# A change to a kernel

A Trainium2 kernel in raw Bass. Each change is traced through the code before it is run; then its result is given, and at the end why.

## The inputs

From the reference program:

~~~python
kernel_name = 'mk_adaln_ffn_d2_seqx_r8_70a462'
~~~

The reference program's inputs, by name, type and shape:

~~~text
x: float32 [128, 32, 256]
itok_B_1_198: int32 [128]
itok_Bx257_0_4111: int32 [128, 257]
itok_B_37_3939: int32 [128]
L0_cond_weights: float32 [200, 32, 32]
L0_ffn_gate_weight: float32 [8, 256]
L0_ffn_gate_lora_A: float32 [16, 256]
L0_ffn_gate_lora_B: float32 [8, 16]
L0_ffn_gate_up_proj: float32 [8, 256, 256]
L0_ffn_down_proj: float32 [8, 128, 256]
L0_ffn_gup_lora_A: float32 [8, 16, 256]
L0_ffn_gup_lora_B: float32 [8, 256, 16]
L0_ffn_down_lora_A: float32 [8, 16, 128]
L0_ffn_down_lora_B: float32 [8, 256, 16]
L1_cond_Wq: float32 [256, 256]
L1_cond_Wk: float32 [128, 256]
L1_cond_Wv: float32 [128, 256]
L1_cond_Wo: float32 [256, 256]
L1_cond_q_norm_scale: float32 [32]
L1_cond_k_norm_scale: float32 [32]
L1_cond_k_blocks: float32 [4112, 4, 16, 32]
L1_cond_v_blocks: float32 [4112, 4, 16, 32]
L1_ffn_w_router: float32 [2, 256]
L1_ffn_w_fc: float32 [2, 1024, 256]
L1_ffn_w_proj: float32 [2, 256, 1024]
~~~

## The kernel

This version passes the check below. Parts that the changes do not touch are left out, as marked.

~~~python
from contextlib import ExitStack
import numpy as np
import concourse.bass as bass
from concourse import mybir
from concourse.alu_op_type import AluOpType as ALU
F32 = mybir.dt.float32
I32 = mybir.dt.int32
ACT = mybir.ActivationFunctionType
AX = mybir.AxisListType
P = 128
B, T, D = 128, 32, 256
NT = B * T // P
BT = P // T
E0, I0, R0 = 8, 128, 16
E1, H1 = 2, 1024
N0 = (2 * B * T + E0 * (P - 1)) // P + 1
N1 = (B * T + E1 * (P - 1)) // P
H, G, HD = 8, 4, 32
KW = G * HD
BLK, NBLK, NPHYS = 16, 257, 4112
WIN = 128
NR = 11
NE = 3
KR = NR * BLK // 2
NK = 2 * KR
NH = H + G
QK = NH * HD
SCALE = 256.0 ** -0.5
EPS = 1e-6
BIG = 65536.0
TWO_PI = 2 * np.pi
# ... lines 32 to 34 left out
def constants():
    at, cols, n = {}, [], 0
    p = np.arange(P)
    def put(name, a):
        nonlocal n
        a = np.broadcast_to(np.asarray(a, np.float32), (P, np.shape(a)[-1]))
        at[name] = (n, n + a.shape[1])
        cols.append(a)
        n += a.shape[1]
# ... lines 44 to 56 left out
    put("pair", np.tile(np.arange(8), NR)[None, :])
# ... lines 58 to 62 left out
    def __init__(self, eng, sem):
        self.eng, self.sem, self.base, self.n = eng, sem, 0, 0
    def link(self, ins):
        self.n += 1
        ins.then_inc(self.sem, 1)
        self.eng.wait_ge(self.sem, self.base + self.n)
    def enter(self, k, per_round):
        self.start = self.base + self.n
        self.base, self.n, self.per_round = self.start + k * per_round, 0, per_round
    def leave(self, rounds):
        assert self.n == self.per_round, (self.n, self.per_round)
        self.base, self.n = self.start + rounds * self.per_round, 0
class Step:
    def __init__(self, s, r, q, n, unroll, full):
        self.s, self.r, self.q, self.n, self.unroll, self.full = s, r, q, n, unroll, full
    def has(self, off):
        return self.full or 0 <= self.s + off < self.n
    def slot(self, off=0):
        return (self.q + off) % self.unroll
    def turn(self, off=0):
        return self.r + (self.q + off) // self.unroll
def skewed(eng, n, unroll, lead, lag, chain=None, per_round=0):
    rounds = (n - lead - lag) // unroll
    for s in range(-lead, lag):
        yield Step(s, s // unroll, s % unroll, n, unroll, False)
    with eng.Fori(0, rounds) as k:
        if chain:
            chain.enter(k, per_round)
        for u in range(lag, lag + unroll):
            yield Step(k * unroll + u, k + u // unroll, u % unroll, n, unroll, True)
        if chain:
            chain.leave(rounds)
    for s in range(lag + rounds * unroll, n + lag):
        yield Step(s, s // unroll, s % unroll, n, unroll, False)
def wait(eng, sem, value):
    if isinstance(value, int):
        if value <= 0:
            return
    else:
        assert value.min_val >= 1, value.min_val
    eng.wait_ge(sem, value)
def col(ap, i, n=1):
    return ap[:, bass.ds(i, n)]
def build(nc, at, x, kv_lens, table, cond, consts, cond_w, gate_t, gate_a, gate_bt, gup, down, gup_a, gup_bt,
          down_a, down_bt, wqkv, wo, norm_scale, cache, router1, fc, proj, out):
    with ExitStack() as ctx:
        def sb(name, shape, dt=F32):
            return ctx.enter_context(nc.sbuf_tensor(name, shape, dt))
        def dram(name, shape):
            return nc.dram_tensor(name, shape, F32, kind="Internal").ap()
        def sem(name):
            return ctx.enter_context(nc.semaphore(name))
        def sems(name, n):
            return [sem(f"{name}{i}") for i in range(n)]
        bank = [ctx.enter_context(nc.psum_tensor(f"bank{i}", [P, 512], F32)) for i in range(8)]
        cw_dram = dram("cond_w_by_batch", [B * T, T])
        slots0 = dram("slots0_in", [N0 * P, D])
        slots0_out = dram("slots0_out", [N0 * P, D])
        x1_dram = dram("x1_rows", [B * T, D])
        copies = dram("written_blocks", [NE * B * BLK, 2 * KW])
# ... lines 123 to 125 left out
        rows = sb("rows", [P, NT * D])
        qt = sb("qt", [P, NT * 2 * P])
        experts = sb("experts", [P, 8192])
        kvring = sb("kvring", [KR, 8 * 4 * KW])
        work = sb("work", [P, 10240])
        wqkv_sb = sb("wqkv_sb", [P, 2 * 512])
        wo_sb = sb("wo_sb", [P, 2 * D])
# ... lines 133 to 145 left out
        guard = sb("guard", [P, 1])
        angle_i = sb("angle_i", [P, NT * 16], I32)
        entry_i = sb("entry_i", [P, NE], I32)
        dest_i = sb("dest_i", [P, NT], I32)
        read_i = sb("read_i", [KR, 2 * B], I32)
        delta = sb("delta", [P, B])
        logit0 = sb("logit0", [P, NT * E0])
        logit1 = sb("logit1", [P, NT * E1])
        route = sb("route", [P, 9 * 256])
        slot_i = sb("slot_i", [P, 3 * NT], I32)
# ... lines 156 to 159 left out
        def c(name):
            a, b = at[name]
            return cst[:, a:b]
        ident = c("ident")
# ... lines 164 to 190 left out
        os_ = [work[:, 2304 + k * 256:2560 + k * 256] for k in range(4)]
        s2_in, s2_out = sems("slot_tile_in", 4), sems("slot_tile_stored", 4)
        s2_t, s2_tc, s2_g, s2_sg, s2_a, s2_ta, s2_tac, s2_d, s2_dc = (sem("l0_" + n) for n in (
            "turned", "turned_copied", "gate_up", "silu", "hidden", "hidden_turned", "hidden_turned_copied",
            "down", "down_copied"))
# ... lines 196 to 198 left out
        qkv = [work[:, 4096 + k * 512:4608 + k * 512] for k in range(4)]
        x1t = [work[:, 6144 + k * 256:6400 + k * 256] for k in range(2)]
        sq = [work[:, 6656 + k * 384:7040 + k * 384] for k in range(2)]
        xn, xg, rc, rs = (work[:, 7424 + k * 384:7808 + k * 384] for k in range(4))
        x1a = work[:, 8960:9216]
        ms, sd, rinv = ([work[:, 9216 + k * 32 + j * 16:9228 + k * 32 + j * 16] for j in range(2)] for k in range(3))
        s3_og, s3_x, s3_st, s3_sc = sems("experts_out_in", 4), sems("x_in", 4), sems("x1_stored", 4), sems("kv_scattered", 4)
        s3_c, s3_t, s3_tc, s3_q, s3_sq, s3_v, s3_ms, s3_sd, s3_xn, s3_qk, s3_tq, s3_tqc = (sem("qkv_" + n) for n in (
            "combined", "turned", "turned_copied", "projected", "squared", "v_copied", "mean_square", "root",
            "normed", "roped", "q_turned", "q_turned_copied"))
        kv = [kvring[:, k * 512:k * 512 + 512] for k in range(8)]
        qbd = [work[:, k * 1024:k * 1024 + 1024] for k in range(2)]
        kt = [work[:, 2048 + k * 176:2224 + k * 176] for k in range(2)]
        dist = [work[:, 2400 + k * 176:2576 + k * 176] for k in range(2)]
        pen = [work[:, 2752 + k * 176:2928 + k * 176] for k in range(2)]
        sc = [work[:, 3104 + k * 352:3456 + k * 352] for k in range(2)]
        pr = [work[:, 3808 + k * 352:4160 + k * 352] for k in range(2)]
        pn = [work[:, 4512 + k * 352:4864 + k * 352] for k in range(2)]
        pt = [work[0:KR, 5216 + k * 512:5728 + k * 512] for k in range(2)]
        ot = [work[:, 6240 + k * 256:6496 + k * 256] for k in range(2)]
        mx, ng, sm, ri = ([work[:, 6752 + k * 8 + j * 4:6754 + k * 8 + j * 4] for j in range(2)] for k in range(4))
        junk = [work[:, 6784 + k * 256:7040 + k * 256] for k in range(2)]
        s4_in = sems("cache_rows_in", 8)
# ... lines 222 to 248 left out
        copies_pairs = copies.rearrange("(n r) f -> n (r f)", r=2)
        cache_blocks = cache.rearrange("(n r) f -> n (r f)", r=BLK)
        cache_pairs = cache.rearrange("(n r) f -> n (r f)", r=2)
# ... lines 252 to 258 left out
        def stage3_drained(eng):
            eng.wait_ge(s3_tq, NT)
            for k in range(4):
                eng.wait_ge(s3_st[k], 16 * NT // 4)
                eng.wait_ge(s3_sc[k], 16 * NT // 4)
        @block.sync
        def _(sp):
# ... lines 266 to 285 left out
            for st in skewed(sp, N0, 4, 3, 5):
                if st.has(3):
                    wait(sp, s2_t, st.s)
                    sp.dma_start(xs[st.slot(3)], slots0[bass.ds((st.s + 3) * P, P), :]).then_inc(s2_in[st.slot(3)], 16)
                if st.has(-1):
                    sp.wait_ge(s2_dc, st.s)
                    sp.dma_start(slots0_out[bass.ds((st.s - 1) * P, P), :], os_[st.slot(-1)]).then_inc(
                        s2_out[st.slot(-1)], 16)
# ... lines 294 to 329 left out
        def _(pool):
            def gather(dst, src, index, done, bound=None):
                kw = {} if bound is None else {"bounds_check": bound, "oob_is_err": False}
                pool.indirect_dma_start(dst, None, src, bass.IndirectOffsetOnAxis(ap=index, axis=0), **kw).then_inc(done, 16)
            def scatter(dst, src, index, done, bound=None):
                kw = {} if bound is None else {"bounds_check": bound, "oob_is_err": False}
                pool.indirect_dma_start(dst, bass.IndirectOffsetOnAxis(ap=index, axis=0), src, None, **kw).then_inc(done, 16)
# ... lines 337 to 349 left out
            for i in range(NT):
                for j in range(2):
                    scatter(slots0, rows[:, i * D:i * D + D], slot_i[:, j * NT + i:j * NT + i + 1], s_sc0)
            pool.wait_ge(s_idx, 1)
            for b in range(8):
                gather(kv[b], cache_pairs, read_i[:, b:b + 1], s4_in[b], NPHYS * 8 - 1)
            for k in range(4):
                pool.wait_ge(s2_out[k], 16 * ((N0 + 3 - k) // 4))
            for i in range(NT + 3):
                if i < NT:
# ... lines 360 to 362 left out
                if i >= 3:
                    pool.wait_ge(s3_qk, i - 2)
                    pool.wait_ge(s3_v, i - 2)
                    scatter(copies, qkv[(i - 3) % 4][:, 2 * P:512], dest_i[:, i - 3:i - 2], s3_sc[(i - 3) % 4],
                            NE * B * BLK - 1)
            for k in range(4):
                pool.wait_ge(s3_sc[k], 16 * NT // 4)
            for b in range(B + 2):
                if 8 <= b < B:
                    pool.wait_ge(s4_pv, b - 7)
                    gather(kv[b % 8], cache_pairs, read_i[:, b:b + 1], s4_in[b % 8], NPHYS * 8 - 1)
                if b >= 2:
                    c0 = b - 2
                    pool.wait_ge(s4_in[c0 % 8], 32 * (c0 // 8) + 16)
                    gather(kv[c0 % 8], copies_pairs, read_i[:, B + c0:B + c0 + 1], s4_in[c0 % 8], NE * B * 8 - 1)
            pool.wait_ge(s_slot, 2)
            pool.wait_ge(s4_wc, NT)
            for i in range(NT):
# ... lines 381 to 387 left out
        def _(act):
# ... lines 389 to 415 left out
            for st in skewed(act, N0, 4, 1, 2):
# ... lines 417 to 420 left out
                if st.has(0):
                    act.wait_ge(s2_ta, st.s + 1)
                    wait(act, s2_d, st.s - 1)
                    act.activation(hat[st.q % 2], bank[4 + st.q % 2][:, 0:P], ACT.Copy).then_inc(s2_tac, 1)
            for st in skewed(act, NT, 4, 1, 4):
                if st.has(1):
# ... lines 427 to 429 left out
                if st.has(0):
                    act.wait_ge(s3_q, st.s + 1)
                    wait(act, s3_ms, st.s - 1)
                    act.activation(sq[st.q % 2], bank[2 + st.q % 2][:, 0:QK], ACT.Square).then_inc(s3_sq, 1)
                    wait(act, s3_sc[st.q], 16 * st.turn())
                    act.activation(qkv[st.q][:, QK:512], bank[2 + st.q % 2][:, QK:512], ACT.Copy).then_inc(s3_v, 1)
                    act.wait_ge(s3_ms, st.s + 1)
                    wait(act, s3_xn, st.s - 1)
                    act.activation(sd[st.q % 2], ms[st.q % 2], ACT.Sqrt, bias=c("eps"), scale=1.0 / HD).then_inc(s3_sd, 1)
                if st.has(-1):
                    act.wait_ge(s3_tq, st.s)
                    act.activation(col(qt, (st.s - 1) * 2 * P, 2 * P), bank[4 + st.slot(-1) % 2][:, 0:2 * P],
                                   ACT.Copy).then_inc(s3_tqc, 1)
            stage3_drained(act)
            act.wait_ge(s_idx, 1)
            for st in skewed(act, B, 8, 4, 7):
                if st.q % 2 == 1 and st.has(-2):
                    tile = 2 * st.turn(-3) + st.slot(-3) // 4
                    pair = st.slot(-3) // 2 % 2
                    act.wait_ge(s4_pv, st.s - 1)
                    dst = ot[st.slot(-3) // 4].rearrange("p (h b t) -> p b h t", h=2, b=BT)
                    src = bank[6][:, :].rearrange("p (b g h t) -> p b g h t", b=2, g=G, h=2)
                    for g in range(G):
                        act.activation(dst[HD * g:HD * g + HD, 2 * pair:2 * pair + 2, :, :],
                                       src[HD * g:HD * g + HD, :, g, :, :], ACT.Copy).then_inc(s4_oc, 1)
                if st.has(3):
                    act.wait_ge(s4_kt, st.s + 4)
                    wait(act, s4_s, st.s + 2)
                    act.activation(kt[st.slot(3) % 2], bank[st.slot(3) % 2][:, 0:NK], ACT.Copy).then_inc(s4_ktc, 1)
                    wait(act, s4_pen, st.s + 2)
                    act.activation(dist[st.slot(3) % 2], c("keypos"), ACT.Abs, bias=col(delta, st.s + 3)).then_inc(s4_di, 1)
                if st.has(1):
                    act.wait_ge(s4_ng, st.s + 2)
                    wait(act, s4_pn, st.s)
                    for g in range(2):
                        act.activation(pr[st.slot(1) % 2][:, g * NK:g * NK + NK], sc[st.slot(1) % 2][:, g * NK:g * NK + NK],
                                       ACT.Exp, bias=ng[st.slot(1) % 2][:, g:g + 1], scale=SCALE,
                                       accum_out=sm[st.slot(1) % 2][:, g:g + 1]).then_inc(s4_ex, 1)
                if st.q % 4 == 2 and st.has(-6):
                    tile = 2 * st.turn(-6) + st.slot(-6) // 4
                    act.wait_ge(s4_w, tile + 1)
                    act.activation(col(rows, tile * D, D), bank[7][:, 0:D], ACT.Copy).then_inc(s4_wc, 1)
            act.wait_ge(s_m, 2)
# ... lines 473 to 488 left out
        def _(pe):
# ... lines 490 to 525 left out
            def ranks(onehot, n, turn):
                pe.wait_ge(s_oh, turn)
                pe.matmul(bank[6][:, 0:n], c("before"), onehot, start=True, stop=True)
                pe.matmul(bank[7][:, 0:n], c("ones"), onehot, start=True, stop=True).then_inc(s_rank, 1)
# ... lines 530 to 540 left out
            for st in skewed(pe, N0, 4, 2, 3):
# ... lines 542 to 562 left out
                if st.has(0):
                    q = st.q % 2
                    pe.wait_ge(s2_a, st.s + 1)
                    pe.transpose(bank[4 + q][:, 0:P], ha[q], ident).then_inc(s2_ta, 1)
            for st in skewed(pe, NT, 4, 1, 4):
                if st.has(1):
# ... lines 569 to 573 left out
                if st.has(0):
                    q = st.q % 2
                    pe.wait_ge(s3_tc, st.s + 1)
                    wait(pe, s3_xn, st.s - 1)
                    for h in range(2):
                        mm = pe.matmul(bank[2 + q][:, :], x1t[q][:, h * P:h * P + P], wqkv_sb[:, h * 512:h * 512 + 512],
                                       start=(h == 0), stop=(h == 1))
                    mm.then_inc(s3_q, 1)
                if st.has(-1):
                    q = st.slot(-1)
                    pe.wait_ge(s3_qk, st.s)
                    wait(pe, s3_tqc, st.s - 2)
                    for h in range(2):
                        mm = pe.transpose(bank[4 + q % 2][:, h * P:h * P + P], qkv[q][:, h * P:h * P + P], ident)
                    mm.then_inc(s3_tq, 1)
            for st in skewed(pe, B, 8, 4, 7):
                if st.has(3):
                    q = st.slot(3)
                    pe.wait_ge(s4_in[q], 32 * st.turn(3) + 32)
                    if not st.full and st.s < -1:
                        pe.wait_ge(s3_tqc, NT)
                    for r in range(2):
                        mm = pe.transpose(bank[q % 2][:, r * KR:r * KR + KR], kv[q][:, r * 256:r * 256 + KW], ident[0:KR, 0:KR])
                    mm.then_inc(s4_kt, 1)
                if st.has(2):
                    q, tile = st.slot(2), 2 * st.turn(2) + st.slot(2) // 4
                    pe.wait_ge(s4_ktc, st.s + 3)
                    pe.wait_ge(s4_qbd, G * (tile + 1))
                    wait(pe, s4_ng, st.s + 1)
                    for g in range(2):
                        mm = pe.matmul(bank[2 + q % 2][:, g * NK:g * NK + NK],
                                       qbd[q // 4][:, (q % 4) * 256 + g * P:(q % 4) * 256 + g * P + P], kt[q % 2],
                                       start=True, stop=True)
                    mm.then_inc(s4_s, 1)
                if st.has(-1):
                    q = st.slot(-1)
                    pe.wait_ge(s4_tpc, st.s)
                    if q % 2 == 0:
                        wait(pe, s4_oc, 2 * (st.s - 1))
                    for r in range(2):
                        mm = pe.matmul(bank[6][:, (q % 2) * 256:(q % 2) * 256 + 256], kv[q][:, r * 256 + KW:r * 256 + 2 * KW],
                                       pt[q % 2][:, r * 256:r * 256 + 256], start=(r == 0), stop=(r == 1))
                    mm.then_inc(s4_pv, 1)
                if st.has(0):
                    q = st.q
                    pe.wait_ge(s4_pn, st.s + 1)
                    for r in range(2):
                        for g in range(2):
                            mm = pe.transpose(bank[4 + q % 2][0:KR, (2 * r + g) * P:(2 * r + g) * P + P],
                                              pn[q % 2][:, g * NK + r * KR:g * NK + r * KR + KR], ident)
                    mm.then_inc(s4_tp, 1)
                if st.q % 4 == 2 and st.has(-6):
                    tile, t = 2 * st.turn(-6) + st.slot(-6) // 4, st.slot(-6) // 4
                    pe.wait_ge(s4_oc, 2 * G * (tile + 1))
                    wait(pe, s4_wc, tile)
                    for h in range(2):
                        mm = pe.matmul(bank[7][:, 0:D], ot[t][:, h * P:h * P + P], wo_sb[:, h * D:h * D + D],
                                       start=(h == 0), stop=(h == 1))
                    mm.then_inc(s4_w, 1)
# ... lines 633 to 669 left out
        def _(dve):
# ... lines 671 to 776 left out
            link(dve.tensor_copy(angle_i[:], turns))
            link(dve.tensor_copy(turns, angle_i[:]))
# ... lines 779 to 799 left out
            def by_expert(ap, n):
                return ap.rearrange("p (i e) -> p i e", e=n)
            def spread(ap, n):
                return ap[:, :, None].broadcast_to([P, NT, n])
# ... lines 804 to 808 left out
            def best(logits, onehot, top):
                link(dve.tensor_reduce(top, by_expert(logits, E0), AX.X, ALU.max))
                link(dve.tensor_tensor(by_expert(b_eq, E0), by_expert(logits, E0), spread(top, E0), ALU.is_equal))
                link(dve.tensor_tensor(by_expert(b_eq, E0), by_expert(b_eq, E0), rev, ALU.mult))
                link(dve.tensor_reduce(b_small[:, 96:128], by_expert(b_eq, E0), AX.X, ALU.max))
                link(dve.tensor_tensor(by_expert(onehot, E0), rev, spread(b_small[:, 96:128], E0), ALU.is_equal))
# ... lines 815 to 842 left out
            def pick(onehot, n, dst):
                link(dve.tensor_tensor(b_prod[:, 0:NT * n], onehot, b_slot[:, 0:NT * n], ALU.mult))
                link(dve.tensor_reduce(b_small[:, 64:96], by_expert(b_prod[:, 0:NT * n], n), AX.X, ALU.add))
                return dve.tensor_copy(dst, b_small[:, 64:96])
# ... lines 847 to 878 left out
            for st in skewed(dve, NT, 4, 2, 4, ch, 24):
# ... lines 880 to 890 left out
                if st.has(0):
                    q = st.q % 2
                    dve.wait_ge(s3_sq, st.s + 1)
                    dve.tensor_reduce(ms[q], sq[q].rearrange("p (h d) -> p h d", h=NH), AX.X, ALU.add).then_inc(s3_ms, 1)
                    dve.wait_ge(s3_sd, st.s + 1)
                    dve.wait_ge(s3_v, st.s + 1)
                    link(dve.reciprocal(rinv[q], sd[q]))
                    heads = lambda ap: ap.rearrange("p (h d) -> p h d", h=NH)
                    dve.tensor_tensor(heads(xn), heads(bank[2 + q][:, 0:QK]), rinv[q][:, :, None].broadcast_to([P, NH, HD]),
                                      ALU.mult).then_inc(s3_xn, 1)
                    dve.wait_ge(s3_xn, st.s + 1)
                    link(dve.tensor_tensor(xg, xn, nscale[:], ALU.mult))
                    hv = lambda ap: ap.rearrange("p (h f) -> p h f", f=16)
                    for dst, tab in ((rc, cosine), (rs, sine)):
                        link(dve.tensor_tensor(hv(dst), hv(xg), col(tab, st.s * 16, 16)[:, None, :].broadcast_to([P, 2 * NH, 16]),
                                               ALU.mult))
                    wait(dve, s3_tq, st.s - 3)
                    wait(dve, s3_sc[st.q], 16 * st.turn())
                    lo, hi = (lambda ap: ap.rearrange("p (h w f) -> p h w f", h=NH, w=2)[:, :, 0, :],
                              lambda ap: ap.rearrange("p (h w f) -> p h w f", h=NH, w=2)[:, :, 1, :])
                    o = qkv[st.q][:, 0:QK]
                    link(dve.tensor_tensor(lo(o), lo(rc), hi(rs), ALU.subtract))
                    dve.tensor_tensor(hi(o), hi(rc), lo(rs), ALU.add).then_inc(s3_qk, 1)
            stage3_drained(dve)
            link(dve.memset(work[:, 0:2048], 0.0))
            dve.wait_ge(s3_tqc, NT)
            for st in skewed(dve, B, 8, 4, 7, ch, 10):
                if st.q % 4 == 0 and st.has(4):
                    tile, t = 2 * st.turn(4) + st.slot(4) // 4, st.slot(4) // 4
                    wait(dve, s4_s, st.s)
                    for g in range(G):
                        p0 = HD * g
                        src = qt[p0:p0 + HD, bass.ds(tile * 2 * P, 2 * P)].rearrange("p (h b t) -> p b h t", h=2, b=BT)
                        dst = qbd[t][p0:p0 + HD, :].rearrange("p (b g h t) -> p b g h t", b=BT, g=G, h=2)[:, :, g, :, :]
                        dve.tensor_copy(dst, src).then_inc(s4_qbd, 1)
                if st.has(2):
                    q = st.slot(2) % 2
                    dve.wait_ge(s4_di, st.s + 3)
                    dve.tensor_scalar(pen[q], dist[q], WIN / 2, -1e30, ALU.is_gt, ALU.mult).then_inc(s4_pen, 1)
                    wait(dve, s4_ex, 2 * (st.s + 1))
                    dve.wait_ge(s4_s, st.s + 3)
                    dve.wait_ge(s4_pen, st.s + 3)
                    dve.memset(guard[:], 0.0)
                    for g in range(2):
                        dve.tensor_tensor_reduce(sc[q][:, g * NK:g * NK + NK], bank[2 + q][:, g * NK:g * NK + NK], pen[q],
                                                 1.0, -3e38, ALU.add, ALU.max, mx[q][:, g:g + 1]).then_inc(s4_ttr, 1)
                    dve.wait_ge(s4_ttr, 2 * (st.s + 3))
                    dve.tensor_scalar(ng[q], mx[q], -SCALE, None, ALU.mult).then_inc(s4_ng, 1)
                if st.has(1):
                    q = st.slot(1) % 2
                    dve.wait_ge(s4_ex, 2 * (st.s + 2))
                    link(dve.reciprocal(ri[q], sm[q]))
                    wait(dve, s4_tp, st.s)
# ... lines 944 to 947 left out
                if st.has(0):
                    q = st.q % 2
                    dve.wait_ge(s4_tp, st.s + 1)
                    wait(dve, s4_pv, st.s - 1)
                    dve.tensor_copy(pt[q], bank[4 + q][0:KR, :]).then_inc(s4_tpc, 1)
                if st.q % 4 == 3 and st.has(-7):
                    tile = 2 * st.turn(-7) + st.slot(-7) // 4
# ... lines 955 to 997 left out
def kernel(**inputs):
# ... lines 999 to 1001 left out
    def halves(w):
        return w.reshape(-1, P, w.shape[-1]).transpose(1, 0, 2).reshape(P, -1)
# ... lines 1004 to 1035 left out
    args = [nc.dram_tensor(f"in_{k}", v.shape, mybir.dt.from_np(v.dtype), kind="ExternalInput").ap()
            for k, v in arrays.items()]
    out = nc.dram_tensor("out_x", (B * T, D), F32, kind="ExternalOutput").ap()
# ... lines 1039 to 1041 left out
def norm_rows(q_scale, k_scale):
    row = np.concatenate([np.tile(q_scale, H), np.tile(k_scale, G)])
    return np.broadcast_to(row[None, :], (P, QK))
~~~

## The check

Each version is built for the chip and then run in the instruction-level simulator with its race detector on. The run must end, and the outputs must be finite and agree with the reference within bounds. A version can fail by a data race, a semaphore race, a deadlock, NaN or inf, wrong values, a read of memory that it has not written, or a refusal by the build. The simulator fills memory that was never written with NaN and refuses most reads of bytes that still belong to an earlier tile. The race detector takes semaphore waits and drains, with what follows from them, as order. Queue order serves between TensorE's matmuls and transposes, except in the row-tile case below; on another engine it does not order a compute instruction's write after an earlier compute instruction's read, whatever the distance. It also counts as data races, when nothing orders them, two engines on one PSUM bank and 32-partition quadrant, reads included; two matmuls from different row tiles of one tiling mode into one bank and quadrant; and two Pool instructions in which different Q7 cores both read or both write the same 16 partitions, the cores being counted from each operand's start partition. A wait on an engine's compute instruction covers its earlier compute instructions. Most reads of SBUF or PSUM bytes last written under another tensor's name are refused, padding included.

## Change 1, to the kernel above

~~~diff
--- before.py
+++ after.py
@@ -23,6 +23,8 @@
 NE = 3
 KR = NR * BLK // 2
 NK = 2 * KR
+RING = 16
+AHEAD = 12
 NH = H + G
 QK = NH * HD
 SCALE = 256.0 ** -0.5
@@ -126,7 +128,7 @@
         rows = sb("rows", [P, NT * D])
         qt = sb("qt", [P, NT * 2 * P])
         experts = sb("experts", [P, 8192])
-        kvring = sb("kvring", [KR, 8 * 4 * KW])
+        kvring = sb("kvring", [KR, RING * 4 * KW])
         work = sb("work", [P, 10240])
         wqkv_sb = sb("wqkv_sb", [P, 2 * 512])
         wo_sb = sb("wo_sb", [P, 2 * D])
@@ -144,7 +146,6 @@
         small = sb("small", [P, 96])
         index_work = sb("index_work", [P, 640])
         guard = sb("guard", [P, 1])
-        angle_i = sb("angle_i", [P, NT * 16], I32)
         entry_i = sb("entry_i", [P, NE], I32)
         dest_i = sb("dest_i", [P, NT], I32)
         read_i = sb("read_i", [KR, 2 * B], I32)
@@ -152,6 +153,7 @@
         logit0 = sb("logit0", [P, NT * E0])
         logit1 = sb("logit1", [P, NT * E1])
         route = sb("route", [P, 9 * 256])
+        angle_i = route[:, 1024:1536].bitcast(I32)
         slot_i = sb("slot_i", [P, 3 * NT], I32)
         weight = sb("weight", [P, 3 * NT])
         tile_expert = sb("tile_expert", [P, 80])
@@ -206,7 +208,8 @@
         s3_c, s3_t, s3_tc, s3_q, s3_sq, s3_v, s3_ms, s3_sd, s3_xn, s3_qk, s3_tq, s3_tqc = (sem("qkv_" + n) for n in (
             "combined", "turned", "turned_copied", "projected", "squared", "v_copied", "mean_square", "root",
             "normed", "roped", "q_turned", "q_turned_copied"))
-        kv = [kvring[:, k * 512:k * 512 + 512] for k in range(8)]
+        pbank = [bank[2], bank[3], bank[6], bank[7]]
+        kv = [kvring[:, k * 512:k * 512 + 512] for k in range(RING)]
         qbd = [work[:, k * 1024:k * 1024 + 1024] for k in range(2)]
         kt = [work[:, 2048 + k * 176:2224 + k * 176] for k in range(2)]
         dist = [work[:, 2400 + k * 176:2576 + k * 176] for k in range(2)]
@@ -218,7 +221,7 @@
         ot = [work[:, 6240 + k * 256:6496 + k * 256] for k in range(2)]
         mx, ng, sm, ri = ([work[:, 6752 + k * 8 + j * 4:6754 + k * 8 + j * 4] for j in range(2)] for k in range(4))
         junk = [work[:, 6784 + k * 256:7040 + k * 256] for k in range(2)]
-        s4_in = sems("cache_rows_in", 8)
+        s4_in = sems("cache_rows_in", RING)
         (s4_z, s4_qbd, s4_kt, s4_ktc, s4_s, s4_di, s4_pen, s4_ttr, s4_ng, s4_ex, s4_ri, s4_pn, s4_tp, s4_tpc, s4_pv,
          s4_oc, s4_w, s4_wc, s4_lg) = (sem("att_" + n) for n in (
              "q_zeroed", "q_spread", "k_turned", "k_turned_copied", "scores", "distance", "penalty", "masked",
@@ -287,10 +290,10 @@
                 if st.has(3):
                     wait(sp, s2_t, st.s)
                     sp.dma_start(xs[st.slot(3)], slots0[bass.ds((st.s + 3) * P, P), :]).then_inc(s2_in[st.slot(3)], 16)
-                if st.has(-1):
-                    sp.wait_ge(s2_dc, st.s)
-                    sp.dma_start(slots0_out[bass.ds((st.s - 1) * P, P), :], os_[st.slot(-1)]).then_inc(
-                        s2_out[st.slot(-1)], 16)
+                if st.has(-3):
+                    sp.wait_ge(s2_dc, st.s - 2)
+                    sp.dma_start(slots0_out[bass.ds((st.s - 3) * P, P), :], os_[st.slot(-3)]).then_inc(
+                        s2_out[st.slot(-3)], 16)
             sp.wait_ge(s2_d, N0)
             sp.dma_start(fc_v, fc).then_inc(s_exp1, 16)
             sp.dma_start(proj_v, proj).then_inc(s_exp1, 16)
@@ -351,30 +354,29 @@
                 for j in range(2):
                     scatter(slots0, rows[:, i * D:i * D + D], slot_i[:, j * NT + i:j * NT + i + 1], s_sc0)
             pool.wait_ge(s_idx, 1)
-            for b in range(8):
+            for b in range(RING):
                 gather(kv[b], cache_pairs, read_i[:, b:b + 1], s4_in[b], NPHYS * 8 - 1)
             for k in range(4):
                 pool.wait_ge(s2_out[k], 16 * ((N0 + 3 - k) // 4))
-            for i in range(NT + 3):
+            for i in range(NT + 4):
                 if i < NT:
                     wait(pool, s3_c, i - 3)
                     for j in range(2):
                         gather(og[i % 4][j], slots0_out, slot_i[:, j * NT + i:j * NT + i + 1], s3_og[i % 4])
-                if i >= 3:
-                    pool.wait_ge(s3_qk, i - 2)
-                    pool.wait_ge(s3_v, i - 2)
-                    scatter(copies, qkv[(i - 3) % 4][:, 2 * P:512], dest_i[:, i - 3:i - 2], s3_sc[(i - 3) % 4],
+                if i >= 4:
+                    pool.wait_ge(s3_qk, i - 3)
+                    pool.wait_ge(s3_v, i - 3)
+                    scatter(copies, qkv[i % 4][:, 2 * P:512], dest_i[:, i - 4:i - 3], s3_sc[i % 4],
                             NE * B * BLK - 1)
             for k in range(4):
                 pool.wait_ge(s3_sc[k], 16 * NT // 4)
-            for b in range(B + 2):
-                if 8 <= b < B:
-                    pool.wait_ge(s4_pv, b - 7)
-                    gather(kv[b % 8], cache_pairs, read_i[:, b:b + 1], s4_in[b % 8], NPHYS * 8 - 1)
-                if b >= 2:
-                    c0 = b - 2
-                    pool.wait_ge(s4_in[c0 % 8], 32 * (c0 // 8) + 16)
-                    gather(kv[c0 % 8], copies_pairs, read_i[:, B + c0:B + c0 + 1], s4_in[c0 % 8], NE * B * 8 - 1)
+            for b in range(RING - AHEAD, B + RING - AHEAD):
+                if RING <= b < B:
+                    pool.wait_ge(s4_pv, b - RING + 1)
+                    gather(kv[b % RING], cache_pairs, read_i[:, b:b + 1], s4_in[b % RING], NPHYS * 8 - 1)
+                c0 = b - (RING - AHEAD)
+                pool.wait_ge(s4_in[c0 % RING], 32 * (c0 // RING) + 16)
+                gather(kv[c0 % RING], copies_pairs, read_i[:, B + c0:B + c0 + 1], s4_in[c0 % RING], NE * B * 8 - 1)
             pool.wait_ge(s_slot, 2)
             pool.wait_ge(s4_wc, NT)
             for i in range(NT):
@@ -422,7 +424,7 @@
                     act.wait_ge(s2_ta, st.s + 1)
                     wait(act, s2_d, st.s - 1)
                     act.activation(hat[st.q % 2], bank[4 + st.q % 2][:, 0:P], ACT.Copy).then_inc(s2_tac, 1)
-            for st in skewed(act, NT, 4, 1, 4):
+            for st in skewed(act, NT, 4, 1, 5):
                 if st.has(1):
                     act.wait_ge(s3_t, st.s + 2)
                     wait(act, s3_q, st.s)
@@ -430,45 +432,56 @@
                 if st.has(0):
                     act.wait_ge(s3_q, st.s + 1)
                     wait(act, s3_ms, st.s - 1)
-                    act.activation(sq[st.q % 2], bank[2 + st.q % 2][:, 0:QK], ACT.Square).then_inc(s3_sq, 1)
+                    act.activation(sq[st.q % 2], pbank[st.q][:, 0:QK], ACT.Square).then_inc(s3_sq, 1)
                     wait(act, s3_sc[st.q], 16 * st.turn())
-                    act.activation(qkv[st.q][:, QK:512], bank[2 + st.q % 2][:, QK:512], ACT.Copy).then_inc(s3_v, 1)
+                    act.activation(qkv[st.q][:, QK:512], pbank[st.q][:, QK:512], ACT.Copy).then_inc(s3_v, 1)
+                if st.has(-2):
+                    act.wait_ge(s3_tq, st.s - 1)
+                    act.activation(col(qt, (st.s - 2) * 2 * P, 2 * P), bank[4 + st.slot(-2) % 2][:, 0:2 * P],
+                                   ACT.Copy).then_inc(s3_tqc, 1)
+                if st.has(0):
                     act.wait_ge(s3_ms, st.s + 1)
                     wait(act, s3_xn, st.s - 1)
                     act.activation(sd[st.q % 2], ms[st.q % 2], ACT.Sqrt, bias=c("eps"), scale=1.0 / HD).then_inc(s3_sd, 1)
-                if st.has(-1):
-                    act.wait_ge(s3_tq, st.s)
-                    act.activation(col(qt, (st.s - 1) * 2 * P, 2 * P), bank[4 + st.slot(-1) % 2][:, 0:2 * P],
-                                   ACT.Copy).then_inc(s3_tqc, 1)
             stage3_drained(act)
             act.wait_ge(s_idx, 1)
-            for st in skewed(act, B, 8, 4, 7):
-                if st.q % 2 == 1 and st.has(-2):
-                    tile = 2 * st.turn(-3) + st.slot(-3) // 4
-                    pair = st.slot(-3) // 2 % 2
-                    act.wait_ge(s4_pv, st.s - 1)
-                    dst = ot[st.slot(-3) // 4].rearrange("p (h b t) -> p b h t", h=2, b=BT)
-                    src = bank[6][:, :].rearrange("p (b g h t) -> p b g h t", b=2, g=G, h=2)
+            act.wait_ge(s4_z, 1)
+            act.wait_ge(s3_tqc, NT)
+            for st in skewed(act, B, 8, 4, 9):
+                if st.has(-1):
+                    q = st.slot(-1) % 2
+                    act.wait_ge(s4_ng, st.s)
+                    wait(act, s4_pn, st.s - 2)
+                    for g in range(2):
+                        act.activation(pr[q][:, g * NK:g * NK + NK], sc[q][:, g * NK:g * NK + NK], ACT.Exp,
+                                       bias=ng[q][:, g:g + 1], scale=SCALE, accum_out=sm[q][:, g:g + 1]).then_inc(s4_ex, 1)
+                if st.has(2):
+                    q = st.slot(2) % 2
+                    act.wait_ge(s4_kt, st.s + 3)
+                    wait(act, s4_s, st.s + 1)
+                    act.activation(kt[q], bank[q][:, 0:NK], ACT.Copy).then_inc(s4_ktc, 1)
+                    wait(act, s4_pen, st.s + 1)
+                    act.activation(dist[q], c("keypos"), ACT.Abs, bias=col(delta, st.s + 2)).then_inc(s4_di, 1)
+                if st.q % 4 == 0 and st.has(4):
+                    tile, t = 2 * st.turn(4) + st.slot(4) // 4, st.slot(4) // 4
+                    wait(act, s4_s, st.s)
+                    for g in range(G):
+                        p0 = HD * g
+                        src = qt[p0:p0 + HD, bass.ds(tile * 2 * P, 2 * P)].rearrange("p (h b t) -> p b h t", h=2, b=BT)
+                        dst = qbd[t][p0:p0 + HD, :].rearrange("p (b g h t) -> p b g h t", b=BT, g=G, h=2)[:, :, g, :, :]
+                        act.activation(dst, src, ACT.Copy).then_inc(s4_qbd, 1)
+                if st.q % 2 == 1 and st.has(-6):
+                    pair = st.slot(-7) // 2 % 2
+                    act.wait_ge(s4_pv, st.s - 5)
+                    dst = ot[st.slot(-7) // 4].rearrange("p (h b t) -> p b h t", h=2, b=BT)
+                    src = bank[6 + pair][:, :].rearrange("p (b g h t) -> p b g h t", b=2, g=G, h=2)
                     for g in range(G):
                         act.activation(dst[HD * g:HD * g + HD, 2 * pair:2 * pair + 2, :, :],
                                        src[HD * g:HD * g + HD, :, g, :, :], ACT.Copy).then_inc(s4_oc, 1)
-                if st.has(3):
-                    act.wait_ge(s4_kt, st.s + 4)
-                    wait(act, s4_s, st.s + 2)
-                    act.activation(kt[st.slot(3) % 2], bank[st.slot(3) % 2][:, 0:NK], ACT.Copy).then_inc(s4_ktc, 1)
-                    wait(act, s4_pen, st.s + 2)
-                    act.activation(dist[st.slot(3) % 2], c("keypos"), ACT.Abs, bias=col(delta, st.s + 3)).then_inc(s4_di, 1)
-                if st.has(1):
-                    act.wait_ge(s4_ng, st.s + 2)
-                    wait(act, s4_pn, st.s)
-                    for g in range(2):
-                        act.activation(pr[st.slot(1) % 2][:, g * NK:g * NK + NK], sc[st.slot(1) % 2][:, g * NK:g * NK + NK],
-                                       ACT.Exp, bias=ng[st.slot(1) % 2][:, g:g + 1], scale=SCALE,
-                                       accum_out=sm[st.slot(1) % 2][:, g:g + 1]).then_inc(s4_ex, 1)
-                if st.q % 4 == 2 and st.has(-6):
-                    tile = 2 * st.turn(-6) + st.slot(-6) // 4
+                if st.q % 4 == 3 and st.has(-8):
+                    tile = 2 * st.turn(-8) + st.slot(-8) // 4
                     act.wait_ge(s4_w, tile + 1)
-                    act.activation(col(rows, tile * D, D), bank[7][:, 0:D], ACT.Copy).then_inc(s4_wc, 1)
+                    act.activation(col(rows, tile * D, D), bank[1][:, D:2 * D], ACT.Copy).then_inc(s4_wc, 1)
             act.wait_ge(s_m, 2)
             act.activation(weight[:, 2 * NT:3 * NT], weight[:, 2 * NT:3 * NT], ACT.Exp).then_inc(s_me, 1)
             for st in skewed(act, 2 * N1, 4, 3, 2):
@@ -564,7 +577,7 @@
                     q = st.q % 2
                     pe.wait_ge(s2_a, st.s + 1)
                     pe.transpose(bank[4 + q][:, 0:P], ha[q], ident).then_inc(s2_ta, 1)
-            for st in skewed(pe, NT, 4, 1, 4):
+            for st in skewed(pe, NT, 4, 1, 5):
                 if st.has(1):
                     q = st.slot(1)
                     pe.wait_ge(s3_c, st.s + 2)
@@ -574,60 +587,67 @@
                 if st.has(0):
                     q = st.q % 2
                     pe.wait_ge(s3_tc, st.s + 1)
-                    wait(pe, s3_xn, st.s - 1)
+                    wait(pe, s3_xn, st.s - 3)
                     for h in range(2):
-                        mm = pe.matmul(bank[2 + q][:, :], x1t[q][:, h * P:h * P + P], wqkv_sb[:, h * 512:h * 512 + 512],
+                        mm = pe.matmul(pbank[st.q][:, :], x1t[q][:, h * P:h * P + P], wqkv_sb[:, h * 512:h * 512 + 512],
                                        start=(h == 0), stop=(h == 1))
                     mm.then_inc(s3_q, 1)
-                if st.has(-1):
-                    q = st.slot(-1)
-                    pe.wait_ge(s3_qk, st.s)
-                    wait(pe, s3_tqc, st.s - 2)
+                if st.has(-2):
+                    q = st.slot(-2)
+                    pe.wait_ge(s3_qk, st.s - 1)
+                    wait(pe, s3_tqc, st.s - 3)
                     for h in range(2):
                         mm = pe.transpose(bank[4 + q % 2][:, h * P:h * P + P], qkv[q][:, h * P:h * P + P], ident)
                     mm.then_inc(s3_tq, 1)
-            for st in skewed(pe, B, 8, 4, 7):
+            for st in skewed(pe, B, RING, 4, 11):
+                if st.has(-5):
+                    q = st.slot(-5)
+                    pe.wait_ge(s4_tpc, st.s - 4)
+                    if q % 2 == 0:
+                        wait(pe, s4_oc, 2 * (st.s - 7))
+                    for r in range(2):
+                        mm = pe.matmul(bank[6 + q // 2 % 2][:, (q % 2) * 256:(q % 2) * 256 + 256],
+                                       kv[q][:, r * 256 + KW:r * 256 + 2 * KW], pt[q % 2][:, r * 256:r * 256 + 256],
+                                       start=(r == 0), stop=(r == 1))
+                    mm.then_inc(s4_pv, 1)
+                if st.has(-3):
+                    q = st.slot(-3)
+                    pe.wait_ge(s4_pn, st.s - 2)
+                    wait(pe, s4_tpc, st.s - 4)
+                    for r in range(2):
+                        for g in range(2):
+                            mm = pe.transpose(bank[4 + q % 2][0:KR, (2 * r + g) * P:(2 * r + g) * P + P],
+                                              pn[q % 2][:, g * NK + r * KR:g * NK + r * KR + KR], ident)
+                    mm.then_inc(s4_tp, 1)
+                if st.has(1):
+                    q, tile = st.slot(1), 4 * st.turn(1) + st.slot(1) // 4
+                    pe.wait_ge(s4_ktc, st.s + 2)
+                    pe.wait_ge(s4_qbd, G * (tile + 1))
+                    wait(pe, s4_ng, st.s)
+                    for g in range(2):
+                        mm = pe.matmul(bank[2 + q % 2][:, g * NK:g * NK + NK],
+                                       qbd[q // 4 % 2][:, (q % 4) * 256 + g * P:(q % 4) * 256 + g * P + P], kt[q % 2],
+                                       start=True, stop=True)
+                    mm.then_inc(s4_s, 1)
                 if st.has(3):
                     q = st.slot(3)
                     pe.wait_ge(s4_in[q], 32 * st.turn(3) + 32)
                     if not st.full and st.s < -1:
                         pe.wait_ge(s3_tqc, NT)
+                    wait(pe, s4_ktc, st.s + 2)
+                    if st.q % 4 == 0 and st.has(-9):
+                        pe.wait_ge(s4_wc, 4 * st.turn(-9) + st.slot(-9) // 4 + 1)
                     for r in range(2):
                         mm = pe.transpose(bank[q % 2][:, r * KR:r * KR + KR], kv[q][:, r * 256:r * 256 + KW], ident[0:KR, 0:KR])
                     mm.then_inc(s4_kt, 1)
-                if st.has(2):
-                    q, tile = st.slot(2), 2 * st.turn(2) + st.slot(2) // 4
-                    pe.wait_ge(s4_ktc, st.s + 3)
-                    pe.wait_ge(s4_qbd, G * (tile + 1))
-                    wait(pe, s4_ng, st.s + 1)
-                    for g in range(2):
-                        mm = pe.matmul(bank[2 + q % 2][:, g * NK:g * NK + NK],
-                                       qbd[q // 4][:, (q % 4) * 256 + g * P:(q % 4) * 256 + g * P + P], kt[q % 2],
-                                       start=True, stop=True)
-                    mm.then_inc(s4_s, 1)
-                if st.has(-1):
-                    q = st.slot(-1)
-                    pe.wait_ge(s4_tpc, st.s)
-                    if q % 2 == 0:
-                        wait(pe, s4_oc, 2 * (st.s - 1))
-                    for r in range(2):
-                        mm = pe.matmul(bank[6][:, (q % 2) * 256:(q % 2) * 256 + 256], kv[q][:, r * 256 + KW:r * 256 + 2 * KW],
-                                       pt[q % 2][:, r * 256:r * 256 + 256], start=(r == 0), stop=(r == 1))
-                    mm.then_inc(s4_pv, 1)
-                if st.has(0):
-                    q = st.q
-                    pe.wait_ge(s4_pn, st.s + 1)
-                    for r in range(2):
-                        for g in range(2):
-                            mm = pe.transpose(bank[4 + q % 2][0:KR, (2 * r + g) * P:(2 * r + g) * P + P],
-                                              pn[q % 2][:, g * NK + r * KR:g * NK + r * KR + KR], ident)
-                    mm.then_inc(s4_tp, 1)
-                if st.q % 4 == 2 and st.has(-6):
-                    tile, t = 2 * st.turn(-6) + st.slot(-6) // 4, st.slot(-6) // 4
+                if st.q % 4 == 2 and st.has(-7):
+                    tile, t = 4 * st.turn(-7) + st.slot(-7) // 4, st.slot(-7) // 4 % 2
                     pe.wait_ge(s4_oc, 2 * G * (tile + 1))
+                    if not st.full:
+                        wait(pe, s4_ktc, min(st.s + 2, B))
                     wait(pe, s4_wc, tile)
                     for h in range(2):
-                        mm = pe.matmul(bank[7][:, 0:D], ot[t][:, h * P:h * P + P], wo_sb[:, h * D:h * D + D],
+                        mm = pe.matmul(bank[1][:, D:2 * D], ot[t][:, h * P:h * P + P], wo_sb[:, h * D:h * D + D],
                                        start=(h == 0), stop=(h == 1))
                     mm.then_inc(s4_w, 1)
             ranks(onehot1, NT * E1, 2)
@@ -774,8 +794,8 @@
             link(dve.tensor_tensor(ang.rearrange("p (i f) -> p i f", f=16), tokpos[:, :, None].broadcast_to([P, NT, 16]),
                                    c("freq")[:, None, :].broadcast_to([P, NT, 16]), ALU.mult))
             link(dve.tensor_scalar(turns, ang, 1.0 / TWO_PI, None, ALU.mult))
-            link(dve.tensor_copy(angle_i[:], turns))
-            link(dve.tensor_copy(turns, angle_i[:]))
+            link(dve.tensor_copy(angle_i, turns))
+            link(dve.tensor_copy(turns, angle_i))
             for part in (C1, C2, C3):
                 link(dve.scalar_tensor_tensor(out=ang, in0=turns, scalar=-part, in1=ang, op0=ALU.mult, op1=ALU.add))
             link(dve.tensor_scalar(cosine[:], ang, float(np.pi / 2), None, ALU.add))
@@ -876,7 +896,7 @@
                     dve.tensor_copy(os_[q], bank[6 + q % 2][:, 0:D]).then_inc(s2_dc, 1)
             dve.wait_ge(s_w, 16 * 7)
             link(dve.tensor_scalar(nscale[:], nscale[:], 1.0, None, ALU.add))
-            for st in skewed(dve, NT, 4, 2, 4, ch, 24):
+            for st in skewed(dve, NT, 4, 2, 5, ch, 16):
                 if st.has(2):
                     q, tile = st.slot(2), st.s + 2
                     dve.wait_ge(s3_og[q], 32 * st.turn(2) + 32)
@@ -891,67 +911,69 @@
                 if st.has(0):
                     q = st.q % 2
                     dve.wait_ge(s3_sq, st.s + 1)
+                    wait(dve, s3_sd, st.s - 1)
                     dve.tensor_reduce(ms[q], sq[q].rearrange("p (h d) -> p h d", h=NH), AX.X, ALU.add).then_inc(s3_ms, 1)
-                    dve.wait_ge(s3_sd, st.s + 1)
-                    dve.wait_ge(s3_v, st.s + 1)
+                if st.has(-1):
+                    q, q4 = st.slot(-1) % 2, st.slot(-1)
+                    dve.wait_ge(s3_sd, st.s)
+                    dve.wait_ge(s3_v, st.s)
                     link(dve.reciprocal(rinv[q], sd[q]))
                     heads = lambda ap: ap.rearrange("p (h d) -> p h d", h=NH)
-                    dve.tensor_tensor(heads(xn), heads(bank[2 + q][:, 0:QK]), rinv[q][:, :, None].broadcast_to([P, NH, HD]),
+                    dve.tensor_tensor(heads(xn), heads(pbank[q4][:, 0:QK]), rinv[q][:, :, None].broadcast_to([P, NH, HD]),
                                       ALU.mult).then_inc(s3_xn, 1)
-                    dve.wait_ge(s3_xn, st.s + 1)
+                    dve.wait_ge(s3_xn, st.s)
                     link(dve.tensor_tensor(xg, xn, nscale[:], ALU.mult))
                     hv = lambda ap: ap.rearrange("p (h f) -> p h f", f=16)
                     for dst, tab in ((rc, cosine), (rs, sine)):
-                        link(dve.tensor_tensor(hv(dst), hv(xg), col(tab, st.s * 16, 16)[:, None, :].broadcast_to([P, 2 * NH, 16]),
-                                               ALU.mult))
-                    wait(dve, s3_tq, st.s - 3)
-                    wait(dve, s3_sc[st.q], 16 * st.turn())
+                        ins = dve.tensor_tensor(hv(dst), hv(xg), col(tab, (st.s - 1) * 16, 16)[:, None, :].broadcast_to(
+                            [P, 2 * NH, 16]), ALU.mult)
+                    link(ins)
+                    wait(dve, s3_tq, st.s - 4)
+                    wait(dve, s3_sc[q4], 16 * st.turn(-1))
                     lo, hi = (lambda ap: ap.rearrange("p (h w f) -> p h w f", h=NH, w=2)[:, :, 0, :],
                               lambda ap: ap.rearrange("p (h w f) -> p h w f", h=NH, w=2)[:, :, 1, :])
-                    o = qkv[st.q][:, 0:QK]
-                    link(dve.tensor_tensor(lo(o), lo(rc), hi(rs), ALU.subtract))
+                    o = qkv[q4][:, 0:QK]
+                    dve.tensor_tensor(lo(o), lo(rc), hi(rs), ALU.subtract)
                     dve.tensor_tensor(hi(o), hi(rc), lo(rs), ALU.add).then_inc(s3_qk, 1)
             stage3_drained(dve)
-            link(dve.memset(work[:, 0:2048], 0.0))
-            dve.wait_ge(s3_tqc, NT)
-            for st in skewed(dve, B, 8, 4, 7, ch, 10):
-                if st.q % 4 == 0 and st.has(4):
-                    tile, t = 2 * st.turn(4) + st.slot(4) // 4, st.slot(4) // 4
-                    wait(dve, s4_s, st.s)
-                    for g in range(G):
-                        p0 = HD * g
-                        src = qt[p0:p0 + HD, bass.ds(tile * 2 * P, 2 * P)].rearrange("p (h b t) -> p b h t", h=2, b=BT)
-                        dst = qbd[t][p0:p0 + HD, :].rearrange("p (b g h t) -> p b g h t", b=BT, g=G, h=2)[:, :, g, :, :]
-                        dve.tensor_copy(dst, src).then_inc(s4_qbd, 1)
-                if st.has(2):
-                    q = st.slot(2) % 2
-                    dve.wait_ge(s4_di, st.s + 3)
-                    dve.tensor_scalar(pen[q], dist[q], WIN / 2, -1e30, ALU.is_gt, ALU.mult).then_inc(s4_pen, 1)
-                    wait(dve, s4_ex, 2 * (st.s + 1))
-                    dve.wait_ge(s4_s, st.s + 3)
-                    dve.wait_ge(s4_pen, st.s + 3)
-                    dve.memset(guard[:], 0.0)
-                    for g in range(2):
-                        dve.tensor_tensor_reduce(sc[q][:, g * NK:g * NK + NK], bank[2 + q][:, g * NK:g * NK + NK], pen[q],
-                                                 1.0, -3e38, ALU.add, ALU.max, mx[q][:, g:g + 1]).then_inc(s4_ttr, 1)
-                    dve.wait_ge(s4_ttr, 2 * (st.s + 3))
-                    dve.tensor_scalar(ng[q], mx[q], -SCALE, None, ALU.mult).then_inc(s4_ng, 1)
-                if st.has(1):
-                    q = st.slot(1) % 2
-                    dve.wait_ge(s4_ex, 2 * (st.s + 2))
-                    link(dve.reciprocal(ri[q], sm[q]))
-                    wait(dve, s4_tp, st.s)
+            dve.memset(work[:, 0:2048], 0.0).then_inc(s4_z, 1)
+            for st in skewed(dve, B, 8, 4, 9, ch, 2):
+                if st.has(-2):
+                    q = st.q % 2
+                    dve.wait_ge(s4_ex, 2 * (st.s - 1))
+                    wait(dve, s4_tp, st.s - 3)
+                    dve.reciprocal(ri[q], sm[q]).then_inc(s4_ri, 1)
+                if st.has(-4):
+                    q = st.q % 2
+                    dve.wait_ge(s4_tp, st.s - 3)
+                    wait(dve, s4_pv, st.s - 5)
+                    dve.tensor_copy(pt[q], bank[4 + q][0:KR, :]).then_inc(s4_tpc, 1)
+                if st.has(-2):
+                    q = st.q % 2
+                    dve.wait_ge(s4_ri, st.s - 1)
                     for g in range(2):
                         ins = dve.tensor_scalar(pn[q][:, g * NK:g * NK + NK], pr[q][:, g * NK:g * NK + NK], ri[q][:, g:g + 1],
                                                 None, ALU.mult)
                     ins.then_inc(s4_pn, 1)
                 if st.has(0):
                     q = st.q % 2
-                    dve.wait_ge(s4_tp, st.s + 1)
-                    wait(dve, s4_pv, st.s - 1)
-                    dve.tensor_copy(pt[q], bank[4 + q][0:KR, :]).then_inc(s4_tpc, 1)
-                if st.q % 4 == 3 and st.has(-7):
-                    tile = 2 * st.turn(-7) + st.slot(-7) // 4
+                    wait(dve, s4_ex, 2 * (st.s - 1))
+                    dve.wait_ge(s4_s, st.s + 1)
+                    dve.wait_ge(s4_pen, st.s + 1)
+                    dve.memset(guard[:], 0.0)
+                    for g in range(2):
+                        dve.tensor_tensor_reduce(sc[q][:, g * NK:g * NK + NK], bank[2 + q][:, g * NK:g * NK + NK], pen[q],
+                                                 1.0, -3e38, ALU.add, ALU.max, mx[q][:, g:g + 1]).then_inc(s4_ttr, 1)
+                if st.has(1):
+                    q = st.slot(1) % 2
+                    dve.wait_ge(s4_di, st.s + 2)
+                    dve.tensor_scalar(pen[q], dist[q], WIN / 2, -1e30, ALU.is_gt, ALU.mult).then_inc(s4_pen, 1)
+                if st.has(0):
+                    q = st.q % 2
+                    dve.wait_ge(s4_ttr, 2 * (st.s + 1))
+                    dve.tensor_scalar(ng[q], mx[q], -SCALE, None, ALU.mult).then_inc(s4_ng, 1)
+                if st.q % 4 == 0 and st.has(-9):
+                    tile = 2 * st.turn(-9) + st.slot(-9) // 4
                     dve.wait_ge(s4_wc, tile + 1)
                     for e in range(E1):
                         ins = dve.scalar_tensor_tensor(out=junk[e], in0=col(rows, tile * D, D), scalar=1.0,
~~~

### Trace

1. Hunks in order.
- `RING = 16`, `AHEAD = 12`; `kvring` doubles; `angle_i` becomes an I32 view of `route[:, 1024:1536]`.
- `pbank` = banks 2, 3, 6, 7; `kv` and `s4_in` have 16 entries.
- SP: the `slots0_out` store moves from offset -1 to -3.
- Pool: 16 first gathers; the scatter lags by 4; the copies gather for `c0` runs at `b = c0 + 4`.
- ACT stage 3: lag 5, `pbank`, `qt` copy at -2. ACT stage 4: lag 9, takes over the `qbd` copies, new waits `s4_z` and `s3_tqc`, reads `bank[6 + pair]` and `bank[1][:, D:2 * D]`.
- PE stage 3: `pbank`, transposes at -2. PE stage 4: unroll 16, lag 11, PV into banks 6/7, `wo` matmul into bank 1.
- DVE: `angle_i` operands; stage 3 split into offsets 0 and -1 with 16 links; stage 4 reordered with 2 links, `s4_ri`, `s4_z`.

2. Build: does SBUF hold? The printed tensors take, per partition, 4 × 32768 + 40960 + 4096 + 2048 + 9216 + 2560 + 2 × 1024 + 512 + 256 + 3 × 384 + 320 + 128 + 16 = 194384 bytes. The Trainium skill, "SBUF — State Buffer", gives about 208 KiB usable. The constants and several other tensors are left out, so the total cannot be formed. The other views of `route` are left out too; the `angle_i` write is linked before its read.

3. Build: link counts. Old stage 3 had 24/4 = 6 links a step, five printed, so one is in the unprinted block. Now reciprocal, `xg` and `rs` plus that one give 4 × 4 = 16. In stage 4 the old 10 were 8 reciprocals plus 2; the reciprocal is no longer linked, which leaves 2. Both match.

4. Loop bounds and `min_val >= 1`. The PE stage 4 loop has (128 - 15)//16 = 7 rounds, s = 11..122. There `2 * (s - 7)` is at least 8, and the first `wo` step in the loop is s = 14 with tile 1. ACT has 14 rounds, s = 9..120. The last tiles come at ACT s = 135, DVE s = 136 (range ends at 136) and PE s = 134. In DVE stage 3, s = 5 gives `turn(-1)` = 1 and `s - 4` = 1. No assertion trips.

5. SP store. Tile j is stored at step j + 3 after `s2_dc >= j + 1`. N0 = 72, and the tail runs to s = 76, so tile 71 is stored at s = 74.

6. Stage 3 banks. Do banks 6 and 7 still carry stage 2 reads? The Pool gathers follow the `s2_out` waits, which follow `s2_dc`, and PE projects only after that data arrives. PE rewrites `pbank` for tile s after `s3_xn >= s - 3`, so tile s - 4 is read. DVE reads it only after `s3_sd` and `s3_v`, so ACT has left the bank.

7. Stage 3 buffers.
- `ms` has the new `wait(dve, s3_sd, st.s - 1)`.
- `rc` and `rs` of tile j are written after `link(dve.reciprocal(...))`, which covers the previous `lo` and `hi` reads.
- `link(ins)` on `rs` covers `rc`.
- `lo(o)` and `hi(o)` are disjoint, and `s3_qk` covers both.
- `qkv[q4]` for tile s - 1 waits `s3_tq >= s - 4` (tile s - 5) and for its scatter.
- The Pool index `qkv[i % 4]` equals (i - 4) % 4.
- Cycle check: DVE step s needs gather s + 2, which needs `s3_qk >= s - 2`, given at DVE step s - 2. It is live.

8. The kv ring. The gather of b waits `s4_pv >= b - 15`, so batch b - 16 is consumed. PE step s needs the copies gather of s + 3, which sits behind `s4_pv >= s - 8`, given at PE step s - 4. PE waits 32 × turn + 32 on the slot's own semaphore, the full count of both gathers.

9. Stage 4 double buffers, batch j against j - 2.
- `kt` waits `s4_s >= j - 1`; `dist` waits `s4_pen >= j - 1`.
- `pen` follows the `s4_ttr` wait of the previous step.
- `sc`, `mx` and `ng` follow `s4_ex >= 2(j - 1)`; `pr` and `sm` follow `s4_pn >= j - 1`.
- `ri` and `pn` follow `s4_tp >= j - 1`; `pt` follows `s4_pv >= j - 1`.
- Banks 4/5 wait `s4_tpc >= j - 1`; banks 2/3 wait `s4_ng >= j - 1`.
- PV for even j waits `s4_oc >= 2j - 4`, the pair two back, in the same bank.
- `qbd` follows `s4_z`, `s3_tqc` and `s4_s >= s`.
- `ot` of tile T at ACT step 4T + 7 follows `s4_w >= T - 1` at step 4T + 3.
Each of these has its closing wait.

10. Bank 1 now has two uses: K transposes of odd batches in columns 0:176 and `wo` in columns 256:512. Can ACT's `wo` read meet a transpose? Tile 0 is read at ACT step 11. The next bank 1 transpose is batch 15 at PE step 12, behind `pe.wait_ge(s4_wc, 1)`. That pair is ordered.

11. Can PE's `wo` write meet ACT's K read? At PE step 10 (`st.q % 4 == 2`), `has(3)` gives batch 13. The transposes write `bank[1]` and raise `s4_kt` to 14. Then come `s4_oc >= 8`, `s4_ktc >= 12` and no `s4_wc` wait (tile 0), and the matmuls write `bank[1][:, D:2 * D]` on 128 partitions.
- `s4_ktc >= 12` covers batch 11 only.
- `s4_oc` reaches 8 at ACT step 9, whose K copy is also batch 11.
So the matmuls do not wait for the copy of batch 13.

12. The other direction. ACT copies batch 13 at its step 11 with `act.activation(kt[q], bank[q][:, 0:NK], ACT.Copy)`, q = 1, after these waits:
- `s4_kt >= 14` and `s4_s >= 12`, both raised in PE step 10 before the `wo` matmuls;
- `s4_ng >= 11` and `s4_pn >= 9`, from DVE step 10, which needs `s4_tp >= 7`, `s4_pv >= 5` and `s4_s >= 11`, all from PE step 9.
`act.wait_ge(s4_w, tile + 1)` stands later in step 11, after that copy. Nothing orders the TensorE write and the ScalarE read. The Trainium skill, "PSUM — Partial Sum Buffer", states that different columns of one bank and quadrant still collide between two engines. The pair recurs at s = 14, 18 and onward, since s + 3 is always odd there.

13. Weighing. The printed build checks in steps 3 and 4 hold, and the space total is open only through unprinted tensors. No cycle was found, and stage 3 closes. The bank 1 pair of steps 11 and 12 lacks an order on every schedule and is first met at PE step 10 of attention. The version should fail with a PSUM bank conflict, reported as a data race.

Verdict before the run: it fails with a data race (chance of passing: 5 in 100).

### Result

The version failed with a data race.

~~~text
PsumBankConflict: PSUM bank conflict (core 0): Activation READ(bank1) and the earlier PE WRITE(bank1) both use PSUM bank 1, partitions 0-31, and nothing orders them: the earlier instruction is PE instruction #924 and engine Activation is only synchronized with PE instructions through #922.
Prior Instruction I-4598 :  PE Matmult out=[dt.float32@bank1_set+256:[[512, 128], [1, 256]]] in=[dt.float32@wo_sb_set+256:[[512, 128], [1, 256]], dt.float32@work_set+6368:[[10240, 128], [1, 128]]] start_tensor_calc=False stop_tensor_calc=True tile_size=(128, 128) tile_position=(0, 0)  update:S[att_projected]++1
Current Instruction I-3051 : ACT Activation wait:S[att_scores]>=R[Activation_tmp_3004] out=[dt.float32@work_set+2224:[[10240, 128], [1, 176]]] in=[dt.float32@bank1_set:[[512, 128], [1, 176]], 0, 1, 0] func=ActivationFunctionType.Copy  update:S[att_k_turned_copied]++1
~~~

## Trying a fix

Steps 11 and 12 found it: I-4598 is the `wo` matmul writing `bank1` from column 256, PE #924; I-3051 is ACT's odd-batch copy into `kt[1]`, synchronized only through #922. The matmul must wait for `s4_ktc >= st.s + 4`, in the loop too.

~~~diff
--- before.py
+++ after.py
@@ -644,6 +644,5 @@
                     tile, t = 4 * st.turn(-7) + st.slot(-7) // 4, st.slot(-7) // 4 % 2
                     pe.wait_ge(s4_oc, 2 * G * (tile + 1))
-                    if not st.full:
-                        wait(pe, s4_ktc, min(st.s + 2, B))
+                    wait(pe, s4_ktc, st.s + 4 if st.full else min(st.s + 4, B))
                     wait(pe, s4_wc, tile)
                     for h in range(2):
~~~

Count `st.s + 4` covers ACT's copy of batch `st.s + 3`, the latest bank 1 transpose. ACT makes that copy in its step s + 1, before its `s4_w` wait, and it needs only `s4_s >= s + 2` and DVE work fed by earlier PE instructions, so no cycle appears. The tail count stays at 128. Transposes two steps later wait for `s4_wc`. The remaining risk is a later fault in lines left out, or one the first race hid. Chance of passing: 79 in 100.

The patched version passed the check.

The run confirms that the added order closes the bank 1 conflict; the patched version was not run on a chip. It cures the fault, and gives up the overlap of the `wo` matmuls with ACT's copy of batch s + 3; the change's layout stays. The forecast's "it needs only `s4_s >= s + 2` and DVE work" is false: the copy also waits for `s4_kt >= s + 4`, raised earlier in that PE step.

## Why change 1 failed

The rule comes from the message and from the Trainium skill, "PSUM — Partial Sum Buffer": two engines on one bank and quadrant collide even at disjoint columns, with an error status and mostly wrong reads, so a run on a chip is harmed when the two overlap. In the original kernel's attention loop bank 1 held keys alone, and the `wo` output had `bank[7]`.

The trace in hindsight. Steps 11 and 12 decided it, and both hold. Step 2 could not form the SBUF total or see the other views of `route`; steps 3 and 6 inferred a link and the waits of the unprinted stage 3 blocks. The first run reaching attention settles space and link counts, and shows no earlier report on `angle_i`. The patched version differs only in one wait and passed, so steps 5 to 10 hid no fault that the simulator reports.

To carry over. When a change places a second matmul output in spare columns of a PSUM bank that another engine reads, check each read against every TensorE write to the same bank and quadrant, including writes issued after the increment that the reader waits on. Disjoint columns of one bank and quadrant give no protection.
